# A change to a kernel

A Trainium2 kernel in raw Bass. Each change is traced through the code before it is run; then its result is given, and at the end why.

## The inputs

From the reference program:

~~~python
kernel_name = 'mk_gnn_preln_d4_gnn_r32_be0a08'
~~~

The reference program's inputs, by name, type and shape:

~~~text
x: float32 [3125, 128]
src: int32 [103125]
dst: int32 [103125]
edge_attr_64: float32 [103125, 64]
edge_type_16: int32 [103125]
edge_weight1: float32 [103125, 1]
node_type_8: int32 [3125]
node_vec1: float32 [3125, 1]
L0_gnn_msg_W1: float32 [256, 128]
L0_gnn_msg_b1: float32 [128]
L0_gnn_msg_W2: float32 [128, 128]
L0_gnn_msg_b2: float32 [128]
L0_gnn_upd_W1: float32 [256, 128]
L0_gnn_upd_b1: float32 [128]
L0_gnn_upd_W2: float32 [128, 128]
L0_gnn_upd_b2: float32 [128]
L0_gnn_att_W1: float32 [256, 128]
L0_gnn_att_b1: float32 [128]
L0_gnn_att_W2: float32 [128, 1]
L0_gnn_att_b2: float32 [1]
L0_gnn_glb_W: float32 [128, 128]
L0_gnn_glb_b: float32 [128]
L1_gnn_eps: float32 []
L1_gnn_W1: float32 [128, 128]
L1_gnn_b1: float32 [128]
L1_gnn_gamma: float32 [128]
L1_gnn_beta: float32 [128]
L1_gnn_W2: float32 [128, 128]
L1_gnn_b2: float32 [128]
L2_gnn_type_emb: float32 [8, 128]
L2_gnn_Wk: float32 [256, 128]
L2_gnn_Wq: float32 [256, 128]
L2_gnn_Wv: float32 [256, 128]
L2_gnn_rel_scale: float32 [16, 8]
L2_gnn_Wo: float32 [128, 128]
L2_gnn_bo: float32 [128]
L2_gnn_Wskip: float32 [256, 128]
L2_gnn_gamma: float32 [128]
L2_gnn_beta: float32 [128]
L3_gnn_Wq: float32 [128, 128]
L3_gnn_bq: float32 [128]
L3_gnn_Wk: float32 [128, 128]
L3_gnn_bk: float32 [128]
L3_gnn_Wv: float32 [128, 128]
L3_gnn_bv: float32 [128]
L3_gnn_We: float32 [64, 8]
L3_gnn_be: float32 [8]
L3_gnn_Wc1: float32 [1, 32]
L3_gnn_bc1: float32 [32]
L3_gnn_Wc2: float32 [32, 8]
L3_gnn_bc2: float32 [8]
L3_gnn_Wd1: float32 [1, 16]
L3_gnn_bd1: float32 [16]
L3_gnn_Wd2: float32 [16, 8]
L3_gnn_bd2: float32 [8]
L3_gnn_Wo: float32 [128, 128]
L3_gnn_bo: float32 [128]
L3_gnn_gamma: float32 [128]
L3_gnn_beta: float32 [128]
~~~

## The kernel

This version passes the check below. Parts that the changes do not touch are left out, as marked.

~~~python
import numpy as np
import concourse.bass as bass
from concourse import mybir
from contextlib import ExitStack
f32 = mybir.dt.float32
i32 = mybir.dt.int32
bf16 = mybir.dt.bfloat16
ALU = mybir.AluOpType
ACT = mybir.ActivationFunctionType
AX = mybir.AxisListType
P = 128
N = 3125
E = 103125
F = 128
NB = -(-N // P)
# ... lines 16 to 23 left out
ds = bass.ds
# ... lines 25 to 37 left out
    def sem(self, name):
        self.sems.append(self.nc.alloc_semaphore(name=name))
        return self.sems[-1]
# ... lines 41 to 55 left out
    k["before"] = top.sb("before", [P, P])
# ... lines 57 to 144 left out
class EdgeTerms:
# ... lines 146 to 190 left out
        for to, source in jobs:
# ... lines 192 to 227 left out
    def begin_vector(self, dve):
        nc = self.nc
        dve.sem_inc(self.hots, 2)
# ... lines 231 to 241 left out
    def begin_tensor(self, pe):
        pe.sem_inc(self.turned, 2)
        pe.sem_inc(self.done, 2)
# ... lines 245 to 263 left out
    def begin_scalar(self, act):
        act.sem_inc(self.moved, 2)
        act.sem_inc(self.hidden, 2)
# ... lines 267 to 278 left out
def sort_edges(nc, k, key_col, lo_col, keys, rec, chunk_block, ps, scratch, tag, a, ends, loads):
# ... lines 280 to 283 left out
    with ExitStack() as ctx:
# ... lines 285 to 293 left out
        with ExitStack() as ctx2:
# ... lines 295 to 350 left out
            def _(pe):
                for j in range(2):
                    pe.sem_inc(used[j], 1)
# ... lines 354 to 429 left out
        with ExitStack() as ctx2:
            s = Core(nc, ctx2)
            SLOTS = 4
# ... lines 433 to 437 left out
            run = s.sb("run" + tag, [P, 2, G, NB])
            junk = s.sb("junk" + tag, [P, 2, G, P])
            found = s.sb("found" + tag, [P, 2, G, NB + 2])
# ... lines 441 to 443 left out
            pos = s.sb("pos" + tag, [P, SLOTS, G], i32)
# ... lines 445 to 450 left out
            admitted = s.sem("admitted" + tag)
            sent = [[s.sem(f"sent{j}{g}" + tag) for g in range(G)] for j in range(SLOTS)]
# ... lines 453 to 477 left out
            def _(dve):
                dve.sem_inc(used, 2)
                dve.sem_inc(chosen, 2)
                nc.vector.memset(found[:, :, :, NB + 1], WHOLE)
                def ahead(i, j, n):
# ... lines 483 to 490 left out
                    for g in range(n):
                        last = nc.vector.scalar_tensor_tensor(junk[:, b, g, :], krow[:, b, g, :], key_col[:, ds(at + g, 1)], k["before"][:, :],
                                                              ALU.is_equal, ALU.mult, accum_out=found[:, b, g, NB:NB + 1])
                    last.then_inc(used, 1)
                    terms.hot_types(dve, i, j, n == G)
                def positions(i, j, n, again):
                    b = j % 2
                    if n < G:
                        nc.vector.tensor_scalar(found[:, b, 0:n, NB + 1], pad_col[:, NC - n:NC], WHOLE, None, ALU.add)
                    dve.wait_ge(looked, i * 4 + (j + 1))
                    nc.vector.tensor_tensor(found[:, b, 0:n, 0:NB], ps[:, 2 + b, 0:n * NB].rearrange("p (g t) -> p g t", g=n), hot_hi[:, b, 0:n, :], ALU.mult).then_inc(chosen, 1)
                    dve.wait_ge(chosen, i * 4 + (j + 3))
                    nc.vector.tensor_reduce(slot[:, b, 0:n], found[:, b, 0:n, :], AX.X, ALU.add).then_inc(summed, 1)
# ... lines 504 to 506 left out
                    if again:
                        for g in range(n):
                            dve.wait_ge(sent[j][g], i * 16)
                    dve.wait_ge(split, i * 8 + (2 * j + 2))
                    nc.vector.scalar_tensor_tensor(pos[:, j, 0:n], place[:, b, 0:n], NV + 1 - 1.0 / P, share[:, b, 0:n], ALU.mult, ALU.add).then_inc(placed, 1)
# ... lines 512 to 524 left out
            def _(pe):
                pe.sem_inc(added, 2)
# ... lines 527 to 531 left out
                def step(i, j, n, after):
# ... lines 533 to 543 left out
                    for g in range(n):
                        done = nc.tensor.matmul(ps[:, 2 + b, g * NB:(g + 1) * NB], hot_lo_t[:, b, g, :], run[:, b, g, :],
# ... lines 546 to 555 left out
                        step(i, j, G, (i, j + 1) if j + 1 < SLOTS else (i + 1, 0))
                step(QUADS, 0, G, (QUADS, 1, False))
                step(QUADS, 1, tail, None)
            @block.scalar
            def _(act):
                act.sem_inc(kept, 2)
                def step(i, j, n, after, again):
                    b = j % 2
                    act.wait_ge(counted, i * 4 + (j + 1))
                    nc.scalar.activation(run[:, b, 0:n, :].rearrange("p g t -> p (g t)"), ps[:, 0, 0:n * NB], ACT.Copy).then_inc(copied, 1)
                    if after is not None:
                        terms.fill(act, *after)
                    if again:
                        for g in range(n):
                            act.wait_ge(sent[j][g], i * 16)
                    nc.scalar.activation(out[:, j, 0:n, 0:2], keys[:, ds(i * CH + j * G, n), :], ACT.Copy).then_inc(named, 1)
                    act.wait_ge(terms.done, i * 4 + (j + 3))
                    nc.scalar.activation(out[:, j, 0:n, 2:W_REC], ps[:, 4 + b, 0:n * 3 * H].rearrange("p (g w) -> p g w", g=n), ACT.Copy).then_inc(kept, 1)
                terms.begin_scalar(act)
                terms.fill(act, 0, 0)
                for j in range(SLOTS):
                    step(0, j, G, (0, j + 1) if j + 1 < SLOTS else (1, 0), False)
                with act.Fori(1, QUADS) as i:
                    for j in range(SLOTS):
                        step(i, j, G, (i, j + 1) if j + 1 < SLOTS else (i + 1, 0), True)
                step(QUADS, 0, G, (QUADS, 1, False), True)
                step(QUADS, 1, tail, None, True)
            @block.gpsimd
            def _(pool):
                def step(i, j, n):
                    pool.wait_ge(placed, i * 4 + (j + 1))
                    pool.wait_ge(named, i * 4 + (j + 1))
# ... lines 588 to 595 stand in the diff
                step(QUADS, 0, G)
                step(QUADS, 1, tail)
                for j in range(SLOTS):
                    for g in range(G):
                        pool.wait_ge(sent[j][g], 16 * (QUADS + (j == 0 or (j == 1 and g < tail))))
def sorted_index(nc, k, w, rec, g, a, ps):
    NT = -(-NV // P)
    T = 8
    W = rec.shape[1]
    with ExitStack() as ctx:
        c = Core(nc, ctx)
        r = c.sb("rec_in", [P, NV + 1, W])
        turned_sb = c.sb("loc_t", [P, NT, P], bf16)
        turned_src = c.sb("src_t", [P, NT, P])
        kind = c.sb("node_kind", [T, NP], i32)
        shared = c.sb("kind_hot_then_hidden", [HIDC, NP])
        kind_hot, hid = shared[0:T, :], shared
        row = c.sb("vec_row", [1, NP])
        tet = c.sb("tet_first", [P, NP])
        blk = c.sb("blk_f", [1, NV])
        first = c.sb("first_of", [P, NT])
        ids = r[:, :, :].rearrange("p v w -> p (v w)")[:, 0:NT * P].rearrange("p (t n) -> p t n", t=NT)
        lead = c.sb("lead_id", [1, 1])
        loaded, split, turned, moved, stored = c.sem("rec_loaded"), c.sem("rec_split"), c.sem("loc_turned"), c.sem("loc_moved"), c.sem("loc_stored")
        padded, kind_in, vec_in = c.sem("node_padded"), c.sem("kind_loaded"), c.sem("vec_loaded")
        hotted, tet_made, tet_kept = c.sem("kind_hot"), c.sem("tet_made"), c.sem("tet_kept")
        tet_stored = c.sem("tet_stored")
        vec_made, vec_kept, cons_out, cons_biased = c.sem("vec_made"), c.sem("vec_kept"), c.sem("cons_out"), c.sem("cons_biased")
        scaled, led, based, made, ids_stored = c.sem("blk_scaled"), c.sem("ids_led"), c.sem("ids_based"), c.sem("ids_made"), c.sem("ids_stored")
        block = ctx.enter_context(nc.Block())
        full = NV // P
# ... lines 627 to 939 left out
U = 8
# ... lines 941 to 950 left out
def attention_messages(nc, k, w, g, table, ht, ps, tag):
    with ExitStack() as ctx:
# ... lines 953 to 965 left out
        admitted, passed = c.sem("adm" + tag), c.sem("passed" + tag)
        gathered = [[c.sem(f"gat{j}{q}" + tag) for q in range(U)] for j in range(RING)]
        rows_in = [c.sem(f"rin{j}" + tag) for j in range(2)]
        hots = c.sem("hots" + tag)
        spread = c.sem("spread" + tag)
        summed, cut, dotted = c.sem("summed" + tag), c.sem("cut" + tag), c.sem("dotted" + tag)
        gated, weighted, added = c.sem("gated" + tag), c.sem("weighted" + tag), c.sem("added" + tag)
        block = ctx.enter_context(nc.Block())
        CH = RING * U
        PR = U // 2
        @block.sync
        def _(sp):
            for j in range(RING):
                sp.dma_start(idx[:, j, :], g["src"][:, j * U:(j + 1) * U]).then_inc(indexed[j], 16)
            with sp.Fori(0, LOOPS) as i:
                for j in range(RING):
                    sp.wait_ge(hots, i * RING + (j + 1))
                    sp.dma_start(rows[:, j % 2, :], g["loc_row"][ds((i * CH + j * U) * P, U * P)].rearrange("(o n) -> o n", o=1)
                                 .to_broadcast([P, U * P])).then_inc(rows_in[j % 2], 16)
                    for q in range(U):
                        sp.wait_ge(gathered[j][q], i * 16 + 16)
                    sp.sem_inc(passed, 1)
                    sp.dma_start(idx[:, j, :], g["src"][:, ds(i * CH + (CH + j * U), U)]).then_inc(indexed[j], 16)
            for j in range(RING):
                sp.wait_ge(indexed[j], 16 * (LOOPS + 1))
        @block.gpsimd
        def _(pool):
            with pool.Fori(0, LOOPS) as i:
                for j in range(RING):
                    pool.wait_ge(indexed[j], i * 16 + 16)
                    for q in range(U):
                        if q % 2 == 0:
# ... lines 998 to 1005 stand in the diff
            dve.sem_inc(dotted, CH)
            for t in range(NB):
                dve.wait_ge(row_made, t + 1)
                nc.vector.tensor_tensor(here[:, t, :], ps[:, t % 7, 0:2 * F], w["bias0"][:, :], ALU.add).then_inc(row_kept, 1)
            def hot_nodes(i, j):
                dve.wait_ge(rows_in[j % 2], i * (RING // 2 * 16) + (j // 2 * 16 + 16))
                dve.wait_ge(spread, i * (RING * PR) + (j * PR))
                for at in range(0, U * P, 2 * P):
                    last = nc.vector.tensor_scalar(hot_t[:, j % 2, at:at + 2 * P], rows[:, j % 2, at:at + 2 * P], k["part"][:, 0:1], None, ALU.is_equal)
                last.then_inc(hots, 1)
            def dot_att(i, j, m):
                dve.wait_ge(summed, i * (RING * PR) + (j * PR + m + 1))
                if m == 0:
                    dve.wait_ge(gated, i * RING + (j + 1))
                for q in (2 * m, 2 * m + 1):
                    nc.vector.scalar_tensor_tensor(prod[:, j % 2, q, :], there[:, j, q, F:2 * F], 0.0, w["att_w2"][:, :],
                                                   ALU.max, ALU.mult, accum_out=dot[:, j % 2, q:q + 1]).then_inc(dotted, 1)
            def weigh(i, j, m):
                if m == 0:
                    dve.wait_ge(gated, i * RING + (j + 3))
                    dve.wait_ge(added, i * CH + (j * U + U))
                for q in (2 * m, 2 * m + 1):
                    nc.vector.tensor_scalar(hot_s[:, j % 2, q, :], k["iota"][:, :], g["loc"][:, ds(i * CH + (j * U + q), 1)],
                                            att[:, j % 2, q:q + 1], ALU.is_equal, ALU.mult).then_inc(weighted, 1)
            def combine(i, j, before, after):
                for m in range(PR):
                    if before is not None:
                        weigh(*before, m)
                    for q in (2 * m, 2 * m + 1):
                        dve.wait_ge(gathered[j][q], i * 16 + 16)
                    dve.wait_ge(spread, i * (RING * PR) + (2 * PR + j * PR + m + 1))
# ... lines 1037 to 1056 left out
        def _(act):
            act.sem_inc(cut, RING * PR)
            act.sem_inc(gated, 2)
# ... lines 1060 to 1068 left out
        def _(pe):
            pe.sem_inc(spread, 2 * PR)
            pe.sem_inc(added, 2 * U)
# ... lines 1072 to 1111 left out
def collect(nc, k, ps, acc_t, sums, n_sums, tag, scale=None):
    with ExitStack() as ctx:
# ... lines 1114 to 1118 left out
        def _(dve):
            if n_sums:
                nc.vector.tensor_copy(sums[:, :], wide(ps)[:, NP:NP + n_sums]).then_inc(out, 1)
            else:
                dve.sem_inc(out, 1)
# ... lines 1124 to 1170 left out
class PlaceChunks:
    def __init__(self, nc, k, c, order):
# ... lines 1173 to 1189 left out
        self.sent = c.sem("chunks_sent")
# ... lines 1191 to 1199 left out
        for row, to in ((self.g["src_row"], self.rows[:, :, 0:P]), (self.g["loc_row"], self.near[:, :, :])):
# ... lines 1201 to 1236 left out
    def send(self, pool):
# ... lines 1238 to 1240 left out
        for t in range(TILES1):
            self.nc.gpsimd.indirect_dma_start(self.order.table, bass.IndirectOffsetOnAxis(self.place[:, t:t + 1], 0),
                                              self.rows[:, t, :], None).then_inc(self.sent, 16)
        pool.wait_ge(self.sent, 16 * TILES1)
# ... lines 1245 to 1265 left out
        which, first, count = self.part(n)
# ... lines 1267 to 1273 left out
        which, first, count = self.part(n)
        to = (self.order.src, self.order.loc)[which]
# ... lines 1276 to 1402 left out
TABLES = 4
# ... lines 1404 to 1407 left out
def neighbour_adds(nc, k, order, rows, sums, dense, ps, tag):
    with ExitStack() as ctx:
# ... lines 1410 to 1434 left out
        admitted = c.sem("admitted" + tag)
        sent = [c.sem(f"sent{t}" + tag) for t in range(TABLES)]
# ... lines 1437 to 1453 left out
        def _(dve):
# ... lines 1455 to 1476 left out
            def place(i, h, first):
                dve.wait_ge(shifted, half(i, h, 1) + 1)
                if not first:
                    for t in range(TABLES):
                        dve.wait_ge(sent[t], half(i, h, 16 * QUADS) - 16 * QUADS)
# ... lines 1482 to 1527 left out
        def _(act):
# ... lines 1529 to 1542 left out
            def take(i, h, q, first):
                act.wait_ge(summed, quad(i, h, q + 1))
                if not first:
                    for t in range(TABLES):
                        act.wait_ge(sent[t], i * (32 * QUADS) + 16 * (h * QUADS + q - 2 * QUADS + 1))
# ... lines 1548 to 1646 left out
        def _(pool):
# ... lines 1648 to 1652 left out
            def step(i, h, first):
                pool.wait_ge(placed, half(i, h, 1) + 1)
                for q in range(QUADS):
                    pool.wait_ge(made, quad(i, h, q + 1))
                    for t in range(TABLES):
                        if not (first and h == 0 and q == 0):
                            pool.wait_ge(sent[t], i * (32 * QUADS) + 16 * (h * QUADS + q))
                        pool.sem_inc(admitted, 1)
                        nc.gpsimd.indirect_dma_start(sums[t], bass.IndirectOffsetOnAxis(idx[:, h, 4 * q + t:4 * q + t + 1], 0),
                                                     out[:, h, 4 * q + t, :], None, compute_op=ALU.add).then_inc(sent[t], 16)
# ... lines 1663 to 1667 left out
            for t in range(TABLES):
                pool.wait_ge(sent[t], 32 * QUADS * GROUPS)
# ... lines 1670 to 1778 left out
def edge_products(nc, k, g, table, wide_row, here, width, got, spool, ps, tag, terms=None):
    with ExitStack() as ctx:
# ... lines 1781 to 1787 left out
        indexed, admitted, hots, spread = c.sem("indexed" + tag), c.sem("adm" + tag), c.sem("hots" + tag), c.sem("spread" + tag)
        multiplied, summed = c.sem("multiplied" + tag), c.sem("headed" + tag)
        gathered = [[c.sem(f"gat{j}{q}" + tag) for q in range(U)] for j in range(2)]
# ... lines 1791 to 1809 left out
        def _(act):
            if spool is not None:
                with act.Fori(0, ITERS) as i:
                    for j in range(2):
                        for q in range(U):
                            act.wait_ge(gathered[j][q], i * 16 + 16)
                        act.dma_start(spool[:, ds(i * CH + j * U, U), :], there[:, j, :, F:wide_row]).then_inc(spooled[j], 16)
# ... lines 1817 to 1819 left out
        def _(pool):
            def gather(i, j, again):
                pool.wait_ge(indexed, i * 2 + (j + 1))
                if again and spool is not None:
                    pool.wait_ge(spooled[j], i * 16)
                for q in range(U):
                    if q % 2 == 0:
                        pool.wait_ge(multiplied, i * (2 * PR) + (j * PR + q // 2 + 1))
                        pool.sem_inc(admitted, 1)
                    nc.gpsimd.indirect_dma_start(there[:, j, q, :], None, table,
                                                 bass.IndirectOffsetOnAxis(idx[:, j, q:q + 1], 0)).then_inc(gathered[j][q], 16)
# ... lines 1831 to 1836 left out
        def _(dve):
            dve.sem_inc(hots, 2)
            dve.sem_inc(multiplied, 2 * PR)
# ... lines 1840 to 1845 left out
            def combine(i, j):
# ... lines 1847 to 1851 left out
                for m in range(PR):
                    for q in (2 * m, 2 * m + 1):
                        dve.wait_ge(gathered[j][q], i * 16 + 16)
# ... lines 1855 to 1874 left out
        def _(pe):
            pe.sem_inc(spread, 2 * PR)
# ... lines 1877 to 1892 left out
def hgt_pass(nc, k, g, table, query, rec, low, ps):
    tag = "2"
    GROUPS = RING * LOOPS
    with ExitStack() as ctx:
# ... lines 1897 to 1910 left out
        found = c.sb("found_most" + tag, [P, 2])
# ... lines 1912 to 1917 left out
        admitted, landed, hots, spread = c.sem("adm" + tag), c.sem("landed" + tag), c.sem("hots" + tag), c.sem("spread" + tag)
# ... lines 1919 to 1923 left out
        gathered = [[c.sem(f"fetched{j}_{q}_" + tag) for q in range(U)] for j in range(RING)]
        indexed = [c.sem(f"indexed{j}" + tag) for j in range(RING)]
        rows_in = [c.sem(f"rin{j}" + tag) for j in range(2)]
        rel_in = [c.sem(f"rel_in{j}" + tag) for j in range(2)]
        block = ctx.enter_context(nc.Block())
        CH = RING * U
        HALF = U // 2
        records = rec.rearrange("(p v) w -> p v w", p=P)[:, :, 2 + 2 * H:2 + 3 * H]
        @block.sync
        def _(sp):
            for j in range(RING):
                sp.dma_start(idx[:, j, :], g["src"][:, j * U:(j + 1) * U]).then_inc(indexed[j], 16)
            with sp.Fori(0, LOOPS) as i:
                for j in range(RING):
                    sp.wait_ge(hots, i * RING + (j + 1))
                    sp.dma_start(rows[:, j % 2, :], g["loc_row"][ds((i * CH + j * U) * P, U * P)].rearrange("(o n) -> o n", o=1)
                                 .to_broadcast([P, U * P])).then_inc(rows_in[j % 2], 16)
                    sp.wait_ge(scaled, i * RING + (j + 1))
                    sp.dma_start(rel[:, j % 2, :, :], records[:, ds(i * CH + j * U, U), :]).then_inc(rel_in[j % 2], 16)
                    for q in range(U):
                        sp.wait_ge(gathered[j][q], i * 16 + 16)
                    sp.sem_inc(landed, 1)
                    sp.dma_start(idx[:, j, :], g["src"][:, ds(i * CH + (CH + j * U), U)]).then_inc(indexed[j], 16)
            for j in range(2):
                sp.wait_ge(rel_in[j], 16 * LOOPS * RING // 2)
            for j in range(RING):
                sp.wait_ge(indexed[j], 16 * (LOOPS + 1))
        @block.gpsimd
        def _(pool):
            with pool.Fori(0, LOOPS) as i:
                for j in range(RING):
                    pool.wait_ge(indexed[j], i * 16 + 16)
# ... lines 1956 to 1963 stand in the diff
            dve.sem_inc(scaled, 2)
            dve.sem_inc(placed, RING * PIECES)
            nc.vector.memset(shift[:, :], FAR).then_inc(prepared, 1)
            nc.vector.memset(low[:, :], FAR).then_inc(prepared, 1)
            nc.vector.tensor_scalar(empty[:, :], g["loc"][:, :], 0.0, -FAR, ALU.is_lt, ALU.mult).then_inc(prepared, 1)
            nc.vector.tensor_copy(begun[:, :], g["block"][:, :].rearrange("o (n u) -> o n u", u=U)[:, :, 0]).then_inc(prepared, 1)
            for t in range(NB):
                dve.wait_ge(row_made, t + 1)
                nc.vector.tensor_copy(here[:, t, :], ps[:, t % 7, 0:F]).then_inc(row_kept, 1)
            dve.wait_ge(starts, 1)
            nc.vector.tensor_copy(begun_all[:, :], ps[:, WORK, 0:GROUPS]).then_inc(prepared, 1)
            dve.wait_ge(prepared, 5)
            nc.vector.tensor_tensor(passed[:, :, :], k["iota"][:, None, 0:NB].to_broadcast([P, GROUPS, NB]),
                                    begun_all[:, :].rearrange("p (n o) -> p n o", o=1).to_broadcast([P, GROUPS, NB]), ALU.is_lt).then_inc(prepared, 1)
            dve.wait_ge(prepared, 6)
            nc.vector.tensor_scalar(passed[:, :, :], passed[:, :, :], 2 * FAR, FAR, ALU.mult, ALU.subtract).then_inc(prepared, 1)
            dve.wait_ge(prepared, 7)
            def targets(i, j):
                dve.wait_ge(rows_in[j % 2], i * (RING // 2 * 16) + (j // 2 * 16 + 16))
                for at in range(0, U * P, PIECE * P):
                    last = nc.vector.tensor_scalar(hot_t[:, j % 2, at:at + PIECE * P], rows[:, j % 2, at:at + PIECE * P], k["part"][:, 0:1], None, ALU.is_equal)
                last.then_inc(hots, 1)
            def product(i, j, h):
                for q in range(h * HALF, (h + 1) * HALF):
                    dve.wait_ge(gathered[j][q], i * 16 + 16)
                dve.wait_ge(spread, i * (2 * RING) + (2 * j + h + 1))
                nc.vector.tensor_tensor(prod[:, j % 2, h * HALF:(h + 1) * HALF, :], there[:, j, h * HALF:(h + 1) * HALF, 0:F],
                                        ps[:, WORK, :].rearrange("p (q f) -> p q f", q=HALF), ALU.mult).then_inc(multiplied, 1)
            def logits(i, j, first):
                at = i * CH + j * U
                b = j % 2
                dve.wait_ge(multiplied, i * (2 * RING) + (2 * j + 2))
# ... lines 1996 to 2012 left out
            def running(i, j, first):
                b = j % 2
                dve.wait_ge(turned, i * RING + (j + 1))
                nc.vector.tensor_reduce(found[:, b:b + 1], ps[:, WORK, 0:P], AX.X, ALU.max).then_inc(reduced, 1)
# ... lines 2017 to 2019 left out
                nc.vector.scalar_tensor_tensor(shift[:, b:b + 1], found[:, b:b + 1], -1.0, shift[:, 1 - b:2 - b], ALU.mult, ALU.min).then_inc(shifted, 1)
# ... lines 2021 to 2228 left out
SEGS = P // H
SEGC = NV // SEGS
SEGE = SEGC * P
BIG = 1.5e38
def edge_scores(nc, k, g, table, rec, gid, here, run, most, total, spool, ps):
    WIDTH = F + H
    with ExitStack() as ctx:
# ... lines 2236 to 2261 left out
        whole, has, early, pos, hot_seg = run["whole"], run["has"], run["early"], run["pos"], run["hot_seg"]
        order = c.sb("block_order", [1, NV], i32)
        ordered, indexed, admitted = c.sem("blocks_ordered"), c.sem("indexed3"), c.sem("adm3")
        hots, spread, multiplied, reduced = c.sem("hots3"), c.sem("spread3p"), c.sem("multiplied3"), c.sem("headed3")
        added, scaled, scored, flipped = c.sem("term_added3"), c.sem("cons_scaled3"), c.sem("scored3"), c.sem("flipped3")
        gathered = [[c.sem(f"gat3{j}{q}") for q in range(U)] for j in range(RING)]
        rows_in = [c.sem(f"rin3{j}") for j in range(2)]
        terms_in = [c.sem(f"terms_in3{j}") for j in range(2)]
        compared, opened, led, topped = c.sem("ids_compared"), c.sem("gate_opened"), c.sem("run_led"), c.sem("run_topped")
        lowered, gapped, faded, lifted = c.sem("whole_lowered"), c.sem("gap_made"), c.sem("fade_made"), c.sem("gaps_lifted")
        based, summed, laid_out = c.sem("sum_based"), c.sem("run_summed"), c.sem("run_laid")
        turned_back = c.sem("run_turned")
        stored = [c.sem(f"run_stored{n}") for n in range(2)]
        ids_in, ranked = c.sem("ids_in"), c.sem("last_ranked")
        block = ctx.enter_context(nc.Block())
        PR = U // 2
        CC = RING // 2
        records = rec.rearrange("(p v) w -> p v w", p=P)[:, 0:NV, 2:2 + 2 * H].rearrange("p (s c) w -> p c s w", s=SEGS)
        loc_rows = g["loc_row"].rearrange("(s c p) -> c s p", s=SEGS, p=P)
        src = g["src"][:, 0:NV].rearrange("p (s c) -> p c s", s=SEGS)
        @block.sync
        def _(sp):
            with sp.Fori(0, LOOPS) as i:
                for j in range(RING):
                    half = slice(j % 2 * U, (j % 2 + 1) * U)
                    sp.wait_ge(hots, i * RING + (j + 1))
                    sp.dma_start(rows[:, j % 2, :].rearrange("q (s p) -> q s p", p=P),
                                 loc_rows[ds(i * CC + j // 2, 1), half, :].to_broadcast([P, U, P])).then_inc(rows_in[j % 2], 16)
                    sp.wait_ge(scored, i * RING + (j + 1))
                    sp.dma_start(term[:, j % 2, :, :], records[:, ds(i * CC + j // 2, 1), half, :].rearrange("p o s w -> p (o s) w")).then_inc(terms_in[j % 2], 16)
            for j in range(2):
                sp.wait_ge(terms_in[j], 16 * SEGC)
        @block.gpsimd
        def _(pool):
            with pool.Fori(0, LOOPS) as i:
                for j in range(RING):
                    pool.wait_ge(indexed, i * RING + (j + 1))
# ... lines 2299 to 2306 stand in the diff
            dve.sem_inc(scored, 2)
            dve.sem_inc(multiplied, RING * PR)
            for j in range(RING):
                nc.vector.tensor_copy(idx[:, j, :], src[:, j // 2, j % 2 * U:(j % 2 + 1) * U]).then_inc(indexed, 1)
            nc.vector.tensor_copy(order[:, :].rearrange("o (c s) -> o c s", s=SEGS), g["block"][:, :].rearrange("o (s c) -> o c s", s=SEGS)).then_inc(ordered, 1)
            nc.vector.tensor_copy(here[:, :, F:WIDTH], g["cons"][:, :, :]).then_inc(ordered, 1)
            nc.vector.tensor_scalar(ends[:, :], k["iota"][:, 0:SEGS], 1.0, float(SEGC), ALU.add, ALU.mult).then_inc(ordered, 1)
            dve.wait_ge(ordered, 3)
            nc.vector.memset(most[:, 1, P:P + 1], -BIG)
            nc.vector.memset(total[:, 1, P:P + 1], 0.0)
            nc.vector.memset(whole[:, :], BIG)
            nc.vector.scalar_tensor_tensor(rank[:, :], g["count"][:, :], -1.0, g["begin"][:, :], ALU.add, ALU.add).then_inc(ranked, 1)
            nc.vector.tensor_scalar(has[:, :], g["count"][:, :], 0.0, None, ALU.is_gt)
            dve.wait_ge(ranked, 1)
            nc.vector.tensor_scalar(rank_i[:, :], rank[:, :], 0.0, None, ALU.max).then_inc(ranked, 1)
            dve.wait_ge(ranked, 2)
            nc.vector.tensor_scalar(place[:, :], rank_i[:, :], P - 1, None, ALU.bitwise_and).then_inc(ranked, 1)
            nc.vector.tensor_scalar(chunk[:, :], rank_i[:, :], 7, None, ALU.arith_shift_right).then_inc(ranked, 1)
            dve.wait_ge(ranked, 4)
            nc.vector.tensor_tensor(reach[:, :, :], chunk[:, :].rearrange("p (t o) -> p t o", o=1).to_broadcast([P, NB, SEGS]),
                                    ends[:, None, :].to_broadcast([P, NB, SEGS]), ALU.is_ge).then_inc(ranked, 1)
            dve.wait_ge(ranked, 5)
            nc.vector.tensor_reduce(seg[:, :], reach[:, :, :], AX.X, ALU.add).then_inc(ranked, 1)
            dve.wait_ge(ranked, 6)
            nc.vector.tensor_tensor(hot_seg[:, :, :], seg[:, :].rearrange("p (t o) -> p t o", o=1).to_broadcast([P, NB, SEGS]),
                                    k["iota"][:, None, 0:SEGS].to_broadcast([P, NB, SEGS]), ALU.is_equal)
            nc.vector.scalar_tensor_tensor(rank[:, :], seg[:, :], -float(SEGE), g["begin"][:, :], ALU.mult, ALU.add).then_inc(ranked, 1)
            nc.vector.scalar_tensor_tensor(chunk_f[:, :], seg[:, :], -float(SEGC), chunk[:, :], ALU.mult, ALU.add).then_inc(ranked, 1)
            dve.wait_ge(ranked, 8)
            nc.vector.tensor_scalar(early[:, :], rank[:, :], 0.0, None, ALU.is_lt).then_inc(ranked, 1)
            nc.vector.scalar_tensor_tensor(seg_at[:, :], chunk_f[:, :], float(P), place[:, :], ALU.mult, ALU.add).then_inc(ranked, 1)
            dve.wait_ge(ranked, 10)
            nc.vector.tensor_scalar(early[:, :], early[:, :], 2 * BIG, BIG, ALU.mult, ALU.subtract).then_inc(ranked, 1)
            nc.vector.scalar_tensor_tensor(pos[:, :], seg_at[:, :], float(SEGS), seg[:, :], ALU.mult, ALU.add).then_inc(ranked, 1)
# ... lines 2341 to 2369 left out
            def combine(i, j, more, fold=None):
                b = j % 2
                for m in range(PR):
                    for q in (2 * m, 2 * m + 1):
                        dve.wait_ge(gathered[j][q], i * 16 + 16)
# ... lines 2375 to 2414 left out
        def _(act):
            for s in range(SEGS):
                act.dma_start(ids[s * H:(s + 1) * H, :], gid[s * SEGE:(s + 1) * SEGE + 1].rearrange("(o n) -> o n", o=1).to_broadcast([H, SEGE + 1])).then_inc(ids_in, 16)
            def fold(i, n, again):
# ... lines 2419 to 2429 left out
                act.dma_start(spool[ds(t * (P * SEGS), P * SEGS), :].rearrange("(p s) w -> p s w", s=SEGS), laid[:, n, :, :]).then_inc(stored[n], 16)
# ... lines 2431 to 2438 left out
        def _(pe):
            pe.sem_inc(spread, 2 * PR)
            pe.sem_inc(flipped, 2)
            pe.sem_inc(turned_back, 2)
# ... lines 2443 to 2495 left out
            turn_back(LOOPS - 1, 0)
            flip(LOOPS - 1, 1)
            turn_back(LOOPS - 1, 1)
def last_stage(nc, k, w, run, spool, ht, xt, out, ps):
    LAST = N - (NB - 1) * P
    VALS = 2 * H
    with ExitStack() as ctx:
        c = Core(nc, ctx)
        found_rows = c.sb("run_found", [P, NB, VALS])
        v_rows = c.sb("v_rows", [P, NB, F])
        cen_h = c.sb("cen_h", [P, NP])
        fin = c.sb("fin_t", [P, NP])
        wide_row = c.sb("out_rows_then_picked", [P, 2, NB * H * SEGS])
        orow = wide_row[:, 0, :].rearrange("p (t f) -> p t f", f=F)
        picked = wide_row
        carried_in = c.sb("carried_in", [P, 2, NB, H])
        wo_t = c.sb("wo_turned", [F, F])
        wo_c = c.sb("wo_centred", [F, F])
        line = c.sb("end_line", [1, 3, P])
        run_m = c.sb("end_most", [1, P + 1])
        run_s = c.sb("end_total", [1, P + 1])
        part = c.sb("end_parts", [1, 2, P])
        joint = c.sb("joint_most", [P, NB, H])
        scale = c.sb("joint_scale", [P, 2, NB, H])
        mass = c.sb("mass", [P, NB, H])
        inv = c.sb("mass_inv", [P, NB, H])
        agg = c.sb("agg3", [P, 2, 4, F])
        agg_t = c.sb("agg_t3", [P, 2, 512])
        cen = c.sb("cen_last", [P, len(SPANS), 512])
        sq = c.sb("sq_last", [P, 2, 512])
        root = c.sb("root_last", [4, 2, P])
        turned, weight_kept, weight_made = c.sem("wo_turned"), c.sem("wo_kept"), c.sem("wo_centred")
        v_made, v_kept, moved, cen_made, cen_kept = c.sem("v_made"), c.sem("v_kept"), c.sem("h_moved"), c.sem("hc_made"), c.sem("hc_kept")
        ends_turned, line_step, lifted, spread = c.sem("ends_turned"), c.sem("line_steps"), c.sem("line_lifted"), c.sem("carry_spread")
        found, node_step, node_lifted, massed = c.sem("runs_found"), c.sem("node_steps"), c.sem("node_lifted"), c.sem("massed")
# ... lines 2531 to 2536 stand in the diff
        blocks = [range(a // P, b // P) for a, b in SPANS]
# ... lines 2538 to 2543 stand in the diff
        def _(pe):
            for n, col in enumerate((run["most"], run["whole"], run["total"])):
                last = nc.tensor.transpose(ps[0:1, 7, n * P:(n + 1) * P], col, k["ident"][:, :])
            last.then_inc(ends_turned, 1)
            nc.tensor.transpose(ps[:, 6, 128:256], w["l3_Wo"][:, :], k["ident"][:, :]).then_inc(turned, 1)
            pe.wait_ge(weight_kept, 1)
            nc.tensor.matmul(ps[:, 6, 256:384], wo_t[:, :], k["centre"][:, :], start=True, stop=True).then_inc(weight_made, 1)
            for s in range(SP):
                if s == SP - 1:
                    pe.wait_ge(weight_kept, 2)
                for n, t in enumerate(blocks[s]):
                    last = nc.tensor.matmul(ps[:, s, n * P:(n + 1) * P], ht[:, t * P:(t + 1) * P], w["l3_Wv"][:, :], start=True, stop=True,
                                            skip_group_check=True)
                last.then_inc(v_made, 1)
            pe.wait_ge(line_step, 10)
            nc.tensor.matmul(ps[:, 7, 0:P], k["ones"][0:1, :], run_m[:, 0:P], start=True, stop=True, skip_group_check=True)
            nc.tensor.matmul(ps[:, 7, P:2 * P], k["ones"][0:1, :], run_s[:, 0:P], start=True, stop=True, skip_group_check=True).then_inc(spread, 1)
            pe.wait_ge(moved, 1)
            for s, (a, b) in enumerate(SPANS):
                pe.wait_ge(v_kept, s + 1)
                nc.tensor.matmul(ps[:, s, 0:b - a], k["centre"][:, :], fin[:, a:b], start=True, stop=True, skip_group_check=True).then_inc(cen_made, 1)
            for n in range(SP + 4):
                if n < SP:
                    pe.wait_ge(weighed, n + 1)
                    pe.wait_ge(cen_kept, n + 1)
                    for q in range(len(blocks[n])):
                        last = nc.tensor.transpose(ps[:, n, q * P:(q + 1) * P], agg[:, n % 2, q, :], k["ident"][:, :])
                    last.then_inc(agg_turned, 1)
                if 0 <= n - 1 < SP:
                    s, size = n - 1, len(blocks[n - 1]) * P
                    pe.wait_ge(agg_kept, s + 1)
                    nc.tensor.matmul(ps[:, s, 0:size], wo_c[:, :], agg_t[:, s % 2, 0:size], start=True, stop=True, skip_group_check=True).then_inc(projected, 1)
                if 0 <= n - 2 < SP:
# ... lines 2577 to 2596 left out
        def _(dve):
            nc.vector.tensor_scalar(fin[:, :], ht[:, :], w["l3_bo"][:, 0:1], None, ALU.add).then_inc(moved, 1)
            dve.wait_ge(ends_turned, 1)
            for n in range(3):
                nc.vector.tensor_copy(line[:, n, :].rearrange("o (h s) -> o s h", h=H), ps[0:1, 7, n * P:(n + 1) * P].rearrange("o (s h) -> o s h", h=H)).then_inc(line_step, 1)
            nc.vector.memset(run_m[:, 0:1], -BIG).then_inc(line_step, 1)
            nc.vector.memset(run_s[:, 0:1], 0.0).then_inc(line_step, 1)
            dve.wait_ge(line_step, 5)
            nc.vector.tensor_tensor_scan(run_m[:, 1:P + 1], line[:, 1, :], line[:, 0, :], -BIG, ALU.min, ALU.max).then_inc(line_step, 1)
            dve.wait_ge(line_step, 6)
            nc.vector.tensor_tensor(part[:, 0, :], line[:, 0, :], run_m[:, 1:P + 1], ALU.subtract).then_inc(line_step, 1)
            nc.vector.tensor_tensor(part[:, 1, :], line[:, 1, :], run_m[:, 0:P], ALU.min).then_inc(line_step, 1)
            dve.wait_ge(line_step, 8)
            nc.vector.tensor_tensor(part[:, 1, :], part[:, 1, :], run_m[:, 1:P + 1], ALU.subtract).then_inc(line_step, 1)
            for s, (a, b) in enumerate(SPANS):
                dve.wait_ge(v_made, s + 1)
                many = len(blocks[s])
                nc.vector.tensor_tensor(v_rows[:, blocks[s][0]:blocks[s][0] + many, :], ps[:, s, 0:b - a].rearrange("p (t f) -> p t f", f=F),
                                        w["l3_bv"][:, None, :].to_broadcast([P, many, F]), ALU.add).then_inc(v_kept, 1)
                if s == 0:
                    dve.wait_ge(lifted, 1)
                    nc.vector.tensor_tensor(line[:, 0, :], line[:, 2, :], part[:, 0, :], ALU.mult).then_inc(massed, 1)
                    dve.wait_ge(massed, 1)
                    nc.vector.tensor_tensor_scan(run_s[:, 1:P + 1], part[:, 1, :], line[:, 0, :], 0.0, ALU.mult, ALU.add).then_inc(line_step, 1)
            nc.vector.tensor_scalar(xt[:, :], xt[:, :], w["l3_beta"][:, 0:1], None, ALU.add)
            dve.wait_ge(spread, 1)
            for n in range(2):
                nc.vector.tensor_tensor(picked[:, n, :].rearrange("p (t h s) -> p t h s", t=NB, h=H),
                                        run["hot_seg"][:, :, None, :].to_broadcast([P, NB, H, SEGS]),
                                        ps[:, 7, n * P:(n + 1) * P].rearrange("p (o h s) -> p o h s", o=1, h=H).to_broadcast([P, NB, H, SEGS]), ALU.mult).then_inc(node_step, 1)
            for n in range(2):
                dve.wait_ge(node_step, n + 1)
                nc.vector.tensor_reduce(carried_in[:, n, :, :], picked[:, n, :].rearrange("p (t h s) -> p t h s", t=NB, h=H), AX.X, ALU.add).then_inc(node_step, 1)
            dve.wait_ge(node_step, 3)
            nc.vector.tensor_tensor(carried_in[:, 0, :, :], carried_in[:, 0, :, :],
                                    run["early"][:, :].rearrange("p (t o) -> p t o", o=1).to_broadcast([P, NB, H]), ALU.min).then_inc(node_step, 1)
            dve.wait_ge(node_step, 5)
            dve.wait_ge(found, 16 * NB)
            nc.vector.tensor_tensor(joint[:, :, :], found_rows[:, :, 0:H], carried_in[:, 0, :, :], ALU.max).then_inc(node_step, 1)
            dve.wait_ge(node_step, 6)
            nc.vector.tensor_tensor(scale[:, 0, :, :], found_rows[:, :, 0:H], joint[:, :, :], ALU.subtract).then_inc(node_step, 1)
            nc.vector.tensor_tensor(scale[:, 1, :, :], carried_in[:, 0, :, :], joint[:, :, :], ALU.subtract).then_inc(node_step, 1)
            dve.wait_ge(node_lifted, 1)
            nc.vector.tensor_tensor(mass[:, :, :], found_rows[:, :, H:VALS], scale[:, 0, :, :], ALU.mult).then_inc(node_step, 1)
            nc.vector.tensor_tensor(inv[:, :, :], carried_in[:, 1, :, :], scale[:, 1, :, :], ALU.mult).then_inc(node_step, 1)
            dve.wait_ge(node_step, 10)
            nc.vector.tensor_tensor(mass[:, :, :], mass[:, :, :], inv[:, :, :], ALU.add).then_inc(node_step, 1)
            dve.wait_ge(node_step, 11)
            nc.vector.tensor_scalar(inv[:, :, :], mass[:, :, :], 0.5, None, ALU.max).then_inc(node_step, 1)
            dve.wait_ge(node_step, 12)
            nc.vector.reciprocal(inv[:, :, :], inv[:, :, :]).then_inc(node_step, 1)
            nc.vector.tensor_tensor(mass[:, :, :], mass[:, :, :], run["has"][:, :].rearrange("p (t o) -> p t o", o=1).to_broadcast([P, NB, H]), ALU.mult).then_inc(node_step, 1)
            dve.wait_ge(node_step, 14)
            nc.vector.tensor_tensor(mass[:, :, :], mass[:, :, :], inv[:, :, :], ALU.mult).then_inc(node_step, 1)
            dve.wait_ge(node_step, 15)
            for n in range(SP + 4):
                if n < SP:
                    many, at = len(blocks[n]), blocks[n][0]
                    if n >= 2:
                        dve.wait_ge(agg_turned, n - 1)
                    nc.vector.tensor_tensor(agg[:, n % 2, 0:many, :].rearrange("p t (h d) -> p (t h) d", h=H),
                                            v_rows[:, at:at + many, :].rearrange("p t (h d) -> p (t h) d", h=H),
                                            mass[:, at:at + many, :].rearrange("p t (h o) -> p (t h) o", o=1).to_broadcast([P, many * H, DH]), ALU.mult).then_inc(weighed, 1)
                if 0 <= n - 2 < SP:
                    s = n - 2
                    a, b = SPANS[s]
                    dve.wait_ge(projected, s + 1)
                    nc.vector.tensor_tensor(cen[:, s, 0:b - a], ps[:, s, 0:b - a], cen_h[:, a:b], ALU.add).then_inc(centred, 1)
                if 0 <= n - 3 < SP:
                    s = n - 3
                    dve.wait_ge(rooted, s + 1)
                    nc.vector.reciprocal(root[:, s % 2, :], root[:, s % 2, :]).then_inc(inverted, 1)
# ... lines 2669 to 2676 left out
        def _(act):
# ... lines 2678 to 2686 left out
            act.wait_ge(node_step, 8)
            nc.scalar.activation(scale[:, :, :, :], scale[:, :, :, :], ACT.Exp).then_inc(node_lifted, 1)
# ... lines 2689 to 2719 left out
def layer3(nc, k, w, g, rec, table, xt, out, ps):
    with ExitStack() as ctx:
        c = Core(nc, ctx)
        ht = c.sb("ht3", [P, NP])
        spool = c.dram("run_spool", [SEGC * P * SEGS, 2 * H])
        run = {"pos": c.sb("run_pos", [P, NB], i32), "hot_seg": c.sb("hot_seg", [P, NB, SEGS]), "early": c.sb("early", [P, NB]),
# ... lines 2726 to 2729 left out
        with ExitStack() as rctx:
# ... lines 2731 to 2733 left out
            edge_scores(nc, k, g, table, rec, g["ids"], here, run, most, total, spool, ps)
        ends = {"most": most[:, 1, P:P + 1], "total": total[:, 1, P:P + 1], "whole": run["whole"][:, :],
                "pos": run["pos"], "hot_seg": run["hot_seg"], "early": run["early"], "has": run["has"]}
        last_stage(nc, k, w, ends, spool, ht, xt, out, ps)
# ... lines 2738 to 2803 left out
~~~

## The check

Each version is built for the chip and then run in the instruction-level simulator with its race detector on. The run must end, and the outputs must be finite and agree with the reference within bounds. A version can fail by a data race, a semaphore race, a deadlock, NaN or inf, wrong values, a read of memory that it has not written, or a refusal by the build. The simulator fills memory that was never written with NaN and refuses most reads of bytes that still belong to an earlier tile. The race detector takes semaphore waits and drains, with what follows from them, as order. Queue order serves between TensorE's matmuls and transposes, except in the row-tile case below; on another engine it does not order a compute instruction's write after an earlier compute instruction's read, whatever the distance. It also counts as data races, when nothing orders them, two engines on one PSUM bank and 32-partition quadrant, reads included; two matmuls from different row tiles of one tiling mode into one bank and quadrant; and two Pool instructions in which different Q7 cores both read or both write the same 16 partitions, the cores being counted from each operand's start partition. A wait on an engine's compute instruction covers its earlier compute instructions. Most reads of SBUF or PSUM bytes last written under another tensor's name are refused, padding included.

## Change 1, to the kernel above

~~~diff
--- before.py
+++ after.py
@@ -588,8 +588,12 @@
                     pool.wait_ge(kept, i * 4 + (j + 3))
                     pool.sem_inc(admitted, 1)
                     for g in range(n):
+                        if g >= 2:
+                            pool.wait_ge(sent[j][g - 2], i * 16 + 16)
+                        pool.sem_inc(admitted, 1)
                         nc.gpsimd.indirect_dma_start(rec, bass.IndirectOffsetOnAxis(pos[:, j, g:g + 1], 0),
                                                      out[:, j, g, :], None).then_inc(sent[j][g], 16)
+                    pool.wait_ge(sent[j][n - 2], i * 16 + 16)
                 with pool.Fori(0, QUADS) as i:
                     for j in range(SLOTS):
                         step(i, j, G)
@@ -998,8 +1002,14 @@
                             pool.wait_ge(cut, i * RING * PR + (j * PR + q // 2 + 1))
                         pool.wait_ge(dotted, i * CH + (j * U + q + 1))
                         pool.sem_inc(admitted, 1)
+                        if q >= 2:
+                            pool.wait_ge(gathered[j][q - 2], i * 16 + 16)
+                        elif q == 1 and j:
+                            pool.wait_ge(gathered[j - 1][U - 1], i * 16 + 16)
+                        pool.sem_inc(admitted, 1)
                         nc.gpsimd.indirect_dma_start(there[:, j, q, :], None, table,
                                                      bass.IndirectOffsetOnAxis(idx[:, j, q:q + 1], 0)).then_inc(gathered[j][q], 16)
+                    pool.wait_ge(gathered[j][U - 2], i * 16 + 16)
         @block.vector
         def _(dve):
             dve.sem_inc(hots, 2)
@@ -1956,8 +1966,14 @@
                     pool.wait_ge(placed, i * (RING * PIECES) + ((j + 1) * PIECES))
                     pool.sem_inc(admitted, 1)
                     for q in range(U):
+                        if q >= 2:
+                            pool.wait_ge(gathered[j][q - 2], i * 16 + 16)
+                        elif q == 1 and j:
+                            pool.wait_ge(gathered[j - 1][U - 1], i * 16 + 16)
+                        pool.sem_inc(admitted, 1)
                         nc.gpsimd.indirect_dma_start(there[:, j, q, :], None, table,
                                                      bass.IndirectOffsetOnAxis(idx[:, j, q:q + 1], 0)).then_inc(gathered[j][q], 16)
+                    pool.wait_ge(gathered[j][U - 2], i * 16 + 16)
         @block.vector
         def _(dve):
             dve.sem_inc(hots, 2)
@@ -2299,8 +2315,14 @@
                     pool.wait_ge(multiplied, i * (RING * PR) + (j * PR + PR))
                     pool.sem_inc(admitted, 1)
                     for q in range(U):
+                        if q >= 2:
+                            pool.wait_ge(gathered[j][q - 2], i * 16 + 16)
+                        elif q == 1 and j:
+                            pool.wait_ge(gathered[j - 1][U - 1], i * 16 + 16)
+                        pool.sem_inc(admitted, 1)
                         nc.gpsimd.indirect_dma_start(there[:, j, q, :], None, table,
                                                      bass.IndirectOffsetOnAxis(idx[:, j, q:q + 1], 0)).then_inc(gathered[j][q], 16)
+                    pool.wait_ge(gathered[j][U - 2], i * 16 + 16)
         @block.vector
         def _(dve):
             dve.sem_inc(hots, 2)
@@ -2531,6 +2553,7 @@
         weighed, agg_turned, agg_kept, projected = c.sem("weighed3"), c.sem("agg_turned3"), c.sem("agg_kept3"), c.sem("projected3")
         centred, squared, var_ready, rooted = c.sem("centred_last"), c.sem("squared_last"), c.sem("var_last"), c.sem("rooted_last")
         inverted, returned, normed, finished = c.sem("inverted_last"), c.sem("returned_last"), c.sem("normed_last"), c.sem("finished_last")
+        paced = c.sem("paced_last")
         out_turned, out_kept, stored = c.sem("out_turned3"), c.sem("out_kept3"), c.sem("out_stored")
         block = ctx.enter_context(nc.Block())
         SP = len(SPANS)
@@ -2538,6 +2561,9 @@
         @block.gpsimd
         def _(pool):
             for t in range(NB):
+                if t >= 2:
+                    pool.wait_ge(found, 16 * (t - 1))
+                pool.sem_inc(paced, 1)
                 nc.gpsimd.indirect_dma_start(found_rows[:, t, :], None, spool, bass.IndirectOffsetOnAxis(run["pos"][:, t:t + 1], 0)).then_inc(found, 16)
             pool.wait_ge(found, 16 * NB)
         @block.tensor
~~~

### Trace

1. The hunks, in order.
- Sort step on Pool: a wait on `sent[j][g - 2]` and an `admitted` increment before each scatter for g >= 2 (the increment for every g), and a closing wait on `sent[j][n - 2]`.
- `attention_messages`: waits on `gathered[j][q - 2]` or `gathered[j - 1][U - 1]`, another `admitted` increment, and a closing wait on `gathered[j][U - 2]`.
- `hgt_pass`: the same three additions.
- `edge_scores`: the same three additions.
- `last_stage`: a new semaphore `paced`.
- `last_stage` Pool loop: `pool.wait_ge(found, 16 * (t - 1))` from t = 2, and `pool.sem_inc(paced, 1)`.
No buffer, bank, shape or tile index changes.

2. Sort scatters. `sent[j][g]` is a separate semaphore for each slot and column, raised by `.then_inc(sent[j][g], 16)` once per step that uses it. At i = 0, g = 2 the wait is `sent[j][0]` >= 16, and the scatter g = 0 was issued two turns earlier on the same queue. At a middle trip i = 5 the target is 96, and trips 0 to 5 give 6 * 16 = 96. Could a later scatter meet it early? Only the scatter for the same j and g raises that semaphore, and its next trip is issued after this wait. One increment source is outstanding, so the full 16 belongs to the scatter meant.

3. The closing wait, `sent[j][n - 2]` at `i * 16 + 16`. For n = G it names the second last scatter of this step, already issued, so it is met. For the last step, n = `tail`, i = QUADS: with `tail` >= 2 the named column was issued in that step and reaches 16 * (QUADS + 1). With `tail` = 1 the index would be -1, which names column G - 1, and the closing lines show that this column stops at 16 * QUADS. The lines that set `G`, `QUADS` and `tail` are left out. This place stays open, with no finding.

4. Does the sort's wait block anyone? Pool waits only for its own issued DMAs, whose data was gated earlier by `placed`, `named` and `kept`. The vector and scalar waits `sent[j][g]` at `i * 16` concern the previous trip, and Pool issues all of a step before any later one. No cycle follows from these waits.

5. `attention_messages`, U = 8. Trip i = 0, j = 0: q = 0 and q = 1 have no new wait. q = 2 waits `gathered[0][0]` >= 16 and q = 7 waits `gathered[0][5]` >= 16; the closing wait is `gathered[0][6]` >= 16. At j = 1, q = 1 the wait is `gathered[0][7]` >= 16, issued at the end of j = 0 in the same trip. In trip 3 all targets are 64, from four gathers each. On the last trip the targets are LOOPS * 16, which the same number of gathers supplies. Each `gathered[j][q]` has one gather per trip, so no other gather can fill the count. SP and the vector engine only read these semaphores.

6. Could the early waits starve the vector and scalar engines, whose `dotted` and `cut` waits gate Pool? The new waits need only that earlier gathers land, and a landed gather depends on no engine. Pool then comes back to `dotted` exactly as before. The order of needs gains no back edge.

7. `hgt_pass` has the same arithmetic on its own `gathered`: the first trip asks 16, a middle trip i = 4 asks 80, the last LOOPS * 16. `edge_scores` likewise, over RING groups. With j = 0 the `elif` is false, so no index j - 1 = -1 is formed. `admitted` is incremented more often in each, and no printed line waits on it, so no count is displaced.

8. `paced = c.sem("paced_last")` is created on `c` before `nc.Block()`, and is only incremented. The Trainium skill gives 256 semaphores per NeuronCore, of which some are reserved; the live total here cannot be formed from the printed lines, and one more is little.

9. `last_stage` gathers. N = 3125, so NB = 25. All 25 gathers raise the one semaphore `found` by 16. Run by hand: t = 0 and t = 1 are issued without a wait, so two gathers are in flight and up to 32 can arrive. At t = 2 Pool waits `found` >= 16. Which increments satisfy it? Nothing ordered gather 0 before gather 1.

10. Does the queue order them? The Trainium skill's DMA page says a DMA's increment comes as separate +1 writes from up to 16 engines which finish independently, and that two DMAs in flight sharing one semaphore let the later one's early completions fill the count for the earlier one. So 16 may come as 9 from gather 0 and 7 from gather 1, or wholly from gather 1. At t = 3 the target is 32, with gathers 0, 1 and 2 issued and up to 48 able to arrive: still ambiguous. A middle trip t = 12 asks 176 with 12 gathers issued, up to 192. The last, t = 24, asks 368 with 24 issued, up to 384. Every such wait can be met by different increments.

11. Is there data harm as well? Each gather writes its own `found_rows[:, t, :]`, and the vector engine reads only after `dve.wait_ge(found, 16 * NB)` = 400, which needs all 25. That closes both a data race and wrong values. The waits are also always satisfiable: 16 * (t - 1) is below 16 * t, so no hang comes from here.

12. Contrast with the earlier version of this loop: its only waits on `found` asked for the full 400, which no subset of gathers can reach. The intermediate targets are what brings the ambiguity.

13. Weighing. The per-slot waits of the first four hunks hold, apart from the unseen value of `tail`. The paced loop over the shared `found` has two unordered increments at its very first wait, on every schedule, and the race detector should report it as a semaphore race. The forecast is that the version fails there.

Verdict before the run: it fails with a semaphore race (chance of passing: 8 in 100).

### Result

The version failed with a semaphore race.

~~~text
SemaphoreRace: Pool (I-19218) waits for semaphore $122 runs_found >= 16, which can be met by Pool (I-19212) (incremented it to 16) and also by Pool (I-19216) (incremented it to 32): on hardware the wait may pass after either.
~~~

## Trying a fix

Steps 9 and 10 found this: `runs_found`, $122, is `found`, and the wait for 16 at t = 2 may be met by either open gather, I-19212 or I-19216. A repair can keep one outstanding gather per semaphore, so one `found` for each parity of t.

~~~diff
--- before.py
+++ after.py
@@ -2550,5 +2550,6 @@
         v_made, v_kept, moved, cen_made, cen_kept = c.sem("v_made"), c.sem("v_kept"), c.sem("h_moved"), c.sem("hc_made"), c.sem("hc_kept")
         ends_turned, line_step, lifted, spread = c.sem("ends_turned"), c.sem("line_steps"), c.sem("line_lifted"), c.sem("carry_spread")
-        found, node_step, node_lifted, massed = c.sem("runs_found"), c.sem("node_steps"), c.sem("node_lifted"), c.sem("massed")
+        found = [c.sem(f"runs_found{n}") for n in range(2)]
+        node_step, node_lifted, massed = c.sem("node_steps"), c.sem("node_lifted"), c.sem("massed")
         weighed, agg_turned, agg_kept, projected = c.sem("weighed3"), c.sem("agg_turned3"), c.sem("agg_kept3"), c.sem("projected3")
         centred, squared, var_ready, rooted = c.sem("centred_last"), c.sem("squared_last"), c.sem("var_last"), c.sem("rooted_last")
@@ -2563,8 +2564,9 @@
             for t in range(NB):
                 if t >= 2:
-                    pool.wait_ge(found, 16 * (t - 1))
+                    pool.wait_ge(found[t % 2], 16 * (t // 2))
                 pool.sem_inc(paced, 1)
-                nc.gpsimd.indirect_dma_start(found_rows[:, t, :], None, spool, bass.IndirectOffsetOnAxis(run["pos"][:, t:t + 1], 0)).then_inc(found, 16)
-            pool.wait_ge(found, 16 * NB)
+                nc.gpsimd.indirect_dma_start(found_rows[:, t, :], None, spool, bass.IndirectOffsetOnAxis(run["pos"][:, t:t + 1], 0)).then_inc(found[t % 2], 16)
+            for n in range(2):
+                pool.wait_ge(found[n], 16 * ((NB + 1 - n) // 2))
         @block.tensor
         def _(pe):
@@ -2658,5 +2660,6 @@
                                     run["early"][:, :].rearrange("p (t o) -> p t o", o=1).to_broadcast([P, NB, H]), ALU.min).then_inc(node_step, 1)
             dve.wait_ge(node_step, 5)
-            dve.wait_ge(found, 16 * NB)
+            for n in range(2):
+                dve.wait_ge(found[n], 16 * ((NB + 1 - n) // 2))
             nc.vector.tensor_tensor(joint[:, :, :], found_rows[:, :, 0:H], carried_in[:, 0, :, :], ALU.max).then_inc(node_step, 1)
             dve.wait_ge(node_step, 6)
~~~

At t = 2 the even semaphore has only gather 0 behind its 16; at t = 24 it is asked for 192, from 12 finished gathers. The final totals are 208 and 192, 13 and 12 gathers, so the vector engine still waits for all 25 rows. New risks are one more semaphore and a left-out line that uses `found` as a single semaphore; neither looks likely. The sort's `n - 2` still rests on an unseen `tail` of at least 2. Chance of passing: 90 in 100.

The patched version passed the check.

The pass confirms that one gather outstanding per semaphore removes the ambiguity, with the totals 208 and 192 covering all 25 gathers; the patched version was not run on a chip. The patch cures the fault and gives up nothing of the change: gather t still waits for all gathers up to t - 2, so two may be in flight. The other hunks passed together with it, and none was tested alone. That no left-out line uses `found` was a guess, which the pass bears out.

## Why change 1 failed

The rule that decides the case is in the Trainium skill's DMA page: each DMA adds its 16 as separate increments, so two DMAs in flight on one semaphore can fill each other's count. While both are in flight, a wait for less than all that has been issued on the semaphore names neither.

Before the change the waits on `found` asked for 400, which needs all 25 gathers.

On a chip the wait can really pass early, but it only paces issue: the reads of `found_rows` stand behind the full 400, so the printed code shows no wrong data. That is not run.

The trace in hindsight. Steps 9 and 10 decided it. Step 11 holds: 400 is 16 * 25, and the pacing target stays below what has been issued. Step 3 rested on the left-out value of `tail`; the patched version passed with that line unchanged, so the doubt found no failure there, though the value remains unprinted. The same pass settles, for the simulator, the per-slot waits of steps 2 and 5 to 7 and the extra semaphore of step 8.

To carry over. When a wait for an intermediate total is added on a semaphore that several DMAs raise, compare its target with all that can have been added by then. If the DMAs issued can add more than the target, each increment that the wait does not count must be ordered after the wait or after the increments that it does count. Otherwise the wait does not say which of the DMAs in flight has finished, even where a wait for the full total was sound.
